# A change to a kernel

A Trainium2 kernel in raw Bass. Each change is traced through the code before it is run; then its result is given, and at the end why.

## The inputs

The reference program's inputs, by name, type and shape:

~~~text
L0_attn_x: float32 [4, 4096, 512]
L0_attn_Wq: float32 [512, 512]
L0_attn_bq: float32 [512]
L0_attn_Wk: float32 [512, 512]
L0_attn_bk: float32 [512]
L0_attn_Wv: float32 [512, 512]
L0_attn_bv: float32 [512]
L0_attn_Wo: float32 [512, 512]
L0_attn_bo: float32 [512]
L0_ffn_weight: float32 [512, 512]
L0_ffn_bias: float32 [512]
~~~

## The kernel

This version passes the check below.

~~~python
from contextlib import ExitStack
import concourse.bass as bass
from concourse import mybir
F32 = mybir.dt.float32
F32R = mybir.dt.float32r
FP8 = mybir.dt.float8e4
ALU = mybir.AluOpType
ACT = mybir.ActivationFunctionType
AX_X = mybir.AxisListType.X
P = 128
NSEQ, LEN, D = 4, 4096, 512
HEADS, DH = 16, 32
G = D // P
HPG = P // DH
TILES = LEN // P
ROWS = NSEQ * P
BLOCK = 32
NBLK = D // BLOCK
FP6_MAX = 7.5
MX_EPS = 1e-30
DEN_EPS = 1e-6
LN_EPS = 1e-5
FP8_SHIFT = 64.0
WORK0, WORK1, DEN, ATT = range(4)
BANK_ORDER = [
    (("k", 0), WORK0), (("o", 3), WORK1), (("xd", 0), ATT), (("k", 1), WORK0), (("k", 2), WORK1),
    (("f", 0), WORK0), (("k", 3), WORK1), (("q", 0), WORK0), (("xd", 1), ATT), (("q", 1), WORK1),
    (("q", 2), WORK0), (("xd", 2), ATT), (("q", 3), WORK1), (("den", 0), DEN), (("f", 1), WORK0),
    (("xd", 3), ATT), (("f", 2), WORK1), (("kn", 0), ATT), (("f", 3), WORK0),
    (("bc", 0), WORK1), (("bc", 1), ATT), (("v", 0), DEN), (("bc", 2), WORK1), (("bc", 3), ATT),
    (("x", 0), WORK0), (("kn", 1), WORK1), (("att", 0), ATT), (("st", 0), WORK0),
    (("v", 1), DEN), (("x", 1), WORK1), (("o", 0), WORK0), (("att", 1), ATT), (("st", 1), WORK1),
    (("kn", 2), WORK0), (("v", 2), DEN), (("x", 2), WORK1), (("o", 1), WORK0), (("att", 2), ATT), (("st", 2), WORK1),
    (("kn", 3), WORK0), (("v", 3), DEN), (("x", 3), WORK1), (("o", 2), WORK0), (("att", 3), ATT), (("st", 3), WORK1),
]
BANK_OF = dict(BANK_ORDER)
STAGES = [stage for stage, _ in BANK_ORDER]
HALVES = 2
HROWS = ROWS // HALVES
SEL_END = (HALVES - 1) * 32 + (G - 1) * HPG
def tile_of(stage):
    name, n = stage
    if name in ("xd", "f") or stage == ("o", 3):
        return -1
    return 1 if name == "x" else 0
def count(tile, n, per=4):
    return tile * per + n + 1
def build(nc, x, wq, wk, wv, wo, wf, bq, bk, bv, bo, bf, consts, out):
    ctx = ExitStack()
    with ctx:
        def sb(name, shape, dt=F32):
            return ctx.enter_context(nc.sbuf_tensor(name, shape, dt))
        def sem(name):
            return ctx.enter_context(nc.semaphore(name))
        w_hi = {m: sb(f"w{m}_hi", [P, G, D], F32R) for m in "qkvof"}
        w_lo = {m: sb(f"w{m}_lo", [P, G, D], F32R) for m in "qkvof"}
        bias_q = sb("bias_q", [P, G])
        bias_k = sb("bias_k", [P, G])
        minus_bias_q = sb("minus_bias_q", [P, G])
        minus_bias_k = sb("minus_bias_k", [P, G])
        bias_v = sb("bias_v", [P, D])
        bias_o = sb("bias_o", [P, D])
        bias_f = sb("bias_f", [P, D])
        ident = sb("ident", [P, P])
        causal = sb("causal", [P, P])
        den_sel = sb("den_sel", [P, SEL_END + P], F32R)
        bc_sel = sb("bc_sel", [P, G, HALVES, P], F32R)
        minus_half = sb("minus_half", [P, 1])
        x_in = sb("x_in", [P, 2, D])
        xn = sb("xn", [P, D])
        xT_hi = sb("xT_hi", [P, G, ROWS], F32R)
        xT_lo = sb("xT_lo", [P, G, ROWS], F32R)
        exp_t = sb("exp_t", [P, 2, ROWS])
        KT = sb("KT", [P, G, ROWS])
        QT = sb("QT", [P, G, ROWS])
        V = sb("V", [P, NSEQ, D])
        kc = sb("kc", [P, G, ROWS])
        carry = sb("carry", [P, G, NSEQ])
        kcq_hi = sb("kcq_hi", [P, 2, ROWS], F32R)
        kcq_lo = sb("kcq_lo", [P, 2, ROWS], F32R)
        rden = sb("rden", [P, HROWS], F32R)
        Kn = sb("Kn", [P, D])
        A = sb("A", [P, HPG, G, P])
        S = sb("S", [P, NSEQ, G, P])
        oT_hi = sb("oT_hi", [P, G, P], F32R)
        oT_lo = sb("oT_lo", [P, G, P], F32R)
        x_res = sb("x_res", [P, NSEQ, D])
        o_buf = sb("o_buf", [P, 2, D])
        q8 = sb("q8", [P, NSEQ, D], FP8)
        amax = sb("amax", [P, NSEQ, NBLK])
        xs = sb("xs", [P, NSEQ, NBLK])
        rxs = sb("rxs", [P, NSEQ, NBLK])
        xd = sb("xd", [P, D])
        xdT_hi1 = sb("xdT_hi1", [P, G, P], F32R)
        xdT_lo1 = sb("xdT_lo1", [P, G, P], F32R)
        xdT_hi = [oT_hi[:], xdT_hi1[:]]
        xdT_lo = [oT_lo[:], xdT_lo1[:]]
        f_buf = sb("f_buf", [P, 2, D])
        F_PLACE = [0, 1, 0, 2]
        f_out = [f_buf[:, 0, :], f_buf[:, 1, :], f_buf[:, 0, :], xd[:]]
        norms = ("x", "o", "r", "f")
        bn = {n: sb(f"bn_{n}", [P, NSEQ, 6]) for n in norms}
        mv = {n: sb(f"mv_{n}", [P, NSEQ, 2]) for n in norms}
        ve = {n: sb(f"ve_{n}", [P, NSEQ]) for n in norms}
        rs = {n: sb(f"rs_{n}", [P, NSEQ]) for n in norms}
        shift = {n: sb(f"shift_{n}", [P, NSEQ]) for n in norms}
        w_amax = sb("w_amax", [P, G * NBLK])
        work = [ctx.enter_context(nc.psum_tensor(f"work{n}", [P, D], F32)) for n in range(2)]
        den_bank = ctx.enter_context(nc.psum_tensor("den_bank", [P, ROWS], F32))
        att_bank_flat = ctx.enter_context(nc.psum_tensor("att_bank", [P, D], F32))
        att_bank = att_bank_flat[:].rearrange("p (g t) -> p g t", g=G)
        score_bank = [ctx.enter_context(nc.psum_tensor(f"score{j}", [P, G, P], F32)) for j in range(HPG)]
        loaded = sem("loaded")
        x_in_loaded = [sem(f"x_in_loaded{n}") for n in range(2)]
        x_res_loaded = [sem(f"x_res_loaded{n}") for n in range(NSEQ)]
        f_place_free = [sem(f"f_place_free{n}") for n in range(3)]
        half_set = sem("half_set")
        w8_set = sem("w8_set")
        passed = sem("passed")
        set_act = sem("set_act")
        set_dve = sem("set_dve")
        set_pe = sem("set_pe")
        x_tr = sem("x_tr")
        k_mm = sem("k_mm")
        q_mm = sem("q_mm")
        v_mm = sem("v_mm")
        den_mm = sem("den_mm")
        bc_mm = sem("bc_mm")
        kn_tr = sem("kn_tr")
        score_mm = sem("score_mm")
        att_mm = sem("att_mm")
        st_mm = sem("st_mm")
        o_mm = sem("o_mm")
        xd_tr = sem("xd_tr")
        f_mm = sem("f_mm")
        xT_hi_set = sem("xT_hi_set")
        k_clamped = sem("k_clamped")
        q_clamped = sem("q_clamped")
        k_act = sem("k_act")
        q_act = sem("q_act")
        exp_done = {m: sem(f"exp_done_{m}") for m in "kq"}
        kcq_hi_set = sem("kcq_hi_set")
        kn_set = sem("kn_set")
        oT_hi_set = sem("oT_hi_set")
        xdT_hi_set = sem("xdT_hi_set")
        seen = {n: sem(f"seen_{n}") for n in norms}
        joined = {n: sem(f"joined_{n}") for n in norms}
        var_set = {n: sem(f"var_set_{n}") for n in norms}
        xn_set = sem("xn_set")
        xT_set = sem("xT_set")
        k_set = sem("k_set")
        scanned = sem("scanned")
        kc_set = sem("kc_set")
        q_set = sem("q_set")
        v_set = sem("v_set")
        den_clamped = sem("den_clamped")
        den_inverted = sem("den_inverted")
        rden_rounded = sem("rden_rounded")
        rden_set = sem("rden_set")
        qn_set = sem("qn_set")
        a_set = sem("a_set")
        oT_set = sem("oT_set")
        s_set = sem("s_set")
        o_biased = sem("o_biased")
        o_normed = sem("o_normed")
        r_normed = sem("r_normed")
        amax_set = sem("amax_set")
        xs_set = sem("xs_set")
        rxs_set = sem("rxs_set")
        q8_set = sem("q8_set")
        xdT_set = sem("xdT_set")
        f_biased = sem("f_biased")
        f_normed = sem("f_normed")
        rs_set = {n: sem(f"rs_set_{n}") for n in norms}
        rstd_set = {n: sem(f"rstd_set_{n}") for n in norms}
        kcq_set = sem("kcq_set")
        kcq_lo_set = sem("kcq_lo_set")
        r_set = sem("r_set")
        xd_set = sem("xd_set")
        out_set = sem("out_set")
        STAGE = {"k": KT, "q": QT, "v": V, "o": kc}
        W_DRAM = {"k": wk, "q": wq, "v": wv, "o": wo}
        N_SETUP = 4 + 1 + 2 + 3 + 2 + 2
        freed = {"x": (xT_set, 4), "k": (k_act, 4), "q": (q_act, 4), "v": (v_set, 4), "bc": (qn_set, 4),
                 "kn": (kn_set, 4), "st": (s_set, 4), "o": (o_biased, 4), "xd": (xdT_set, 4),
                 "f": (f_biased, 4), "att": (oT_set, 4), "den": (den_clamped, 1)}
        def wait_apart(engine, semaphore, value):
            engine.wait_ge(semaphore, value)
            engine.sem_inc(passed, 1)
        def bank(stage):
            return [work[0], work[1], den_bank, att_bank_flat][BANK_OF[stage]]
        def had_before(stage, here, before):
            at = STAGES.index(stage)
            for back in range(1, at + len(STAGES) + 1):
                turns, other = (at - back) // len(STAGES), STAGES[(at - back) % len(STAGES)]
                if BANK_OF[other] == BANK_OF[stage] and tile_of(other) in (before if turns else here):
                    return other, turns
            return None
        block = ctx.enter_context(nc.Block())
        @block.sync
        def _(sp):
            for s in f_place_free:
                sp.sem_inc(s, 16)
            for m in "kqvo":
                sp.dma_start(STAGE[m][:], W_DRAM[m]).then_inc(loaded, 16)
            sp.dma_start(A[:].rearrange("p j g t -> p (j g t)"), wf).then_inc(loaded, 16)
            sp.dma_start(bias_q[:], bq).then_inc(loaded, 16)
            sp.dma_start(bias_k[:], bk).then_inc(loaded, 16)
            for dst, src in ((bias_v, bv), (bias_o, bo), (bias_f, bf)):
                sp.dma_start(dst[:], src.to_broadcast([P, D])).then_inc(loaded, 16)
            sp.dma_start(ident[:], consts[:, 0:P]).then_inc(loaded, 16)
            sp.dma_start(causal[:], consts[:, P:2 * P]).then_inc(loaded, 16)
            sp.dma_start(xd[:, 0:SEL_END + P], consts[:, 2 * P:2 * P + SEL_END + P]).then_inc(loaded, 16)
            sp.dma_start(exp_t[:].rearrange("p u r -> p (u r)"),
                         consts[:, 3 * P + SEL_END:3 * P + SEL_END + HALVES * D]).then_inc(loaded, 16)
            def load_x(tile, b):
                slot = b % 2
                if b >= 2:
                    sp.wait_ge(xn_set, count(tile, b - 2))
                elif not (isinstance(tile, int) and tile == 0):
                    sp.wait_ge(xn_set, count(tile - 1, b + 2))
                sp.dma_start(x_in[:, slot, :], x[b, bass.ts(tile, P), :]).then_inc(x_in_loaded[slot], 16)
            def load_res(tile, b):
                if not (isinstance(tile, int) and tile == 0):
                    sp.wait_ge(out_set, count(tile - 1, b))
                sp.dma_start(x_res[:, b, :], x[b, bass.ts(tile, P), :]).then_inc(x_res_loaded[b], 16)
            def store(tile, b):
                sp.wait_ge(out_set, count(tile, b))
                sp.dma_start(out[b, bass.ts(tile, P), :], f_out[b]).then_inc(f_place_free[F_PLACE[b]], 16)
            def turn(i, prev, cur, nxt):
                if nxt:
                    load_x(i + 1, 0)
                    load_x(i + 1, 1)
                for b in range(NSEQ):
                    if prev:
                        store(i - 1, b)
                    if cur:
                        load_res(i, b)
                    if nxt and b >= 2:
                        load_x(i + 1, b)
            for b in range(NSEQ):
                load_x(0, b)
            turn(0, False, True, True)
            with sp.Fori(1, TILES - 1) as i:
                turn(i, True, True, True)
            turn(TILES - 1, True, True, False)
            turn(TILES, True, False, False)
            for place, s in enumerate(f_place_free):
                sp.wait_ge(s, 16 * (1 + F_PLACE.count(place) * TILES))
        @block.tensor
        def _(pe):
            pe.wait_ge(set_dve, 4)
            for g in range(G):
                if g >= 2:
                    pe.wait_ge(set_dve, 4 + g - 1)
                for c in range(G):
                    last = nc.tensor.transpose(work[g % 2][:, c * P:(c + 1) * P],
                                               A[:, c, g, :], ident[:])
                last.then_inc(set_pe, 1)
            pe.wait_ge(set_dve, 9)
            pe.wait_ge(set_act, 1)
            def take(i, stage, here, before):
                found = had_before(stage, here, before)
                if found is None:
                    return
                other, turns = found
                reader, per = freed[other[0]]
                pe.wait_ge(reader, count(i + turns + tile_of(other), other[1], per))
            def product3(dst, st_hi, st_lo, mv_hi, mv_lo, groups=range(G)):
                for c in groups:
                    nc.tensor.matmul(dst, st_hi(c), mv_hi(c), start=(c == 0), stop=False)
                    nc.tensor.matmul(dst, st_hi(c), mv_lo(c), start=False, stop=False)
                    last = nc.tensor.matmul(dst, st_lo(c), mv_hi(c), start=False, stop=(c == G - 1))
                return last
            def by_feature(m, g):
                cols = slice(g * P, (g + 1) * P)
                return product3(bank((m, g))[:], lambda c: w_hi[m][:, c, cols], lambda c: w_lo[m][:, c, cols],
                                lambda c: xT_hi[:, c, :], lambda c: xT_lo[:, c, :])
            def by_row(m, b, hi, lo, cols, groups=range(G)):
                return product3(bank((m, b))[:], lambda c: hi[:, c, cols], lambda c: lo[:, c, cols],
                                lambda c: w_hi[m][:, c, :], lambda c: w_lo[m][:, c, :], groups)
            def transposes(stage, src):
                for g in range(G):
                    last = nc.tensor.transpose(bank(stage)[:, g * P:(g + 1) * P], src(g), ident[:])
                return last
            def turn(i, here, before):
                prev, cur, nxt = -1 in here, 0 in here, 1 in here
                def k(g):
                    if cur:
                        take(i, ("k", g), here, before)
                        if g == 0:
                            pe.wait_ge(xT_set, count(i, 3))
                        by_feature("k", g).then_inc(k_mm, 1)
                def q(g):
                    if cur:
                        take(i, ("q", g), here, before)
                        by_feature("q", g).then_inc(q_mm, 1)
                def v(b, c):
                    if cur:
                        if c == 0:
                            take(i, ("v", b), here, before)
                        last = by_row("v", b, xT_hi, xT_lo, slice(b * P, (b + 1) * P), [c])
                        if c == G - 1:
                            last.then_inc(v_mm, 1)
                def den(g):
                    if cur:
                        if g == 0:
                            take(i, ("den", 0), here, before)
                        pe.wait_ge(kcq_lo_set, count(i, g))
                        for u in range(HALVES):
                            window = SEL_END - 32 * u - HPG * g
                            sel = den_sel[:, window:window + P]
                            half = slice(u * HROWS, (u + 1) * HROWS)
                            nc.tensor.matmul(den_bank[:, 0:HROWS], sel, kcq_hi[:, g % 2, half],
                                             start=(g == 0 and u == 0), stop=False)
                            last = nc.tensor.matmul(den_bank[:, 0:HROWS], sel, kcq_lo[:, g % 2, half],
                                                    start=False, stop=(g == G - 1 and u == HALVES - 1))
                        last.then_inc(den_mm, 1)
                def bc(g):
                    if cur:
                        take(i, ("bc", g), here, before)
                        if g == 0:
                            pe.wait_ge(rden_set, count(i, 0, 1))
                        for u in range(HALVES):
                            last = nc.tensor.matmul(bank(("bc", g))[:, u * HROWS:(u + 1) * HROWS],
                                                    bc_sel[:, g, u, :], rden[:], start=True, stop=True)
                        last.then_inc(bc_mm, 1)
                def scores(b, g):
                    if cur:
                        cols = slice(b * P, (b + 1) * P)
                        if b == 0:
                            pe.wait_ge(qn_set, count(i, g))
                        for j in range(HPG):
                            rows = slice(j * DH, (j + 1) * DH)
                            if g == 0 and (b > 0 or not isinstance(i, int) or i > 0):
                                pe.wait_ge(a_set, count(i, b * HPG + j, 16) - HPG)
                            last = nc.tensor.matmul(score_bank[j][:, g, :], KT[rows, g, cols], QT[rows, g, cols],
                                                    start=True, stop=True)
                            if g == G - 1:
                                last.then_inc(score_mm, 1)
                def kn(b):
                    if cur:
                        take(i, ("kn", b), here, before)
                        transposes(("kn", b), lambda g: KT[:, g, b * P:(b + 1) * P]).then_inc(kn_tr, 1)
                def attend(b):
                    if cur:
                        pe.wait_ge(a_set, count(i, b * HPG + HPG - 1, 16))
                        pe.wait_ge(v_set, count(i, b))
                        if not isinstance(i, int) or i > 0:
                            pe.wait_ge(s_set, count(i - 1, b))
                        take(i, ("att", b), here, before)
                        for g in range(G):
                            nc.tensor.matmul(att_bank[:, g, :], S[:, b, g, :], QT[:, g, b * P:(b + 1) * P],
                                             start=True, stop=False, skip_group_check=True)
                            for j in range(HPG):
                                feats = slice((g * HPG + j) * DH, (g * HPG + j + 1) * DH)
                                last = nc.tensor.matmul(att_bank[j * DH:(j + 1) * DH, g, :], V[:, b, feats],
                                                        A[:, j, g, :], start=False, stop=True,
                                                        skip_group_check=True)
                        last.then_inc(att_mm, 1)
                def state(b):
                    if cur:
                        take(i, ("st", b), here, before)
                        pe.wait_ge(kn_set, count(i, b))
                        for g in range(G):
                            for j in range(HPG):
                                feats = slice((g * HPG + j) * DH, (g * HPG + j + 1) * DH)
                                last = nc.tensor.matmul(bank(("st", b))[j * DH:(j + 1) * DH, g * DH:(g + 1) * DH],
                                                        Kn[:, feats], V[:, b, feats], start=True, stop=True)
                        last.then_inc(st_mm, 1)
                def x_transposes(b):
                    if nxt:
                        take(i, ("x", b), here, before)
                        pe.wait_ge(xn_set, count(i + 1, b))
                        transposes(("x", b), lambda g: xn[:, g * P:(g + 1) * P]).then_inc(x_tr, 1)
                def o(tile, b):
                    take(i, ("o", b), here, before)
                    pe.wait_ge(oT_set, count(tile, b))
                    by_row("o", b, oT_hi, oT_lo, slice(0, P)).then_inc(o_mm, 1)
                def xd_transposes(b):
                    if prev:
                        take(i, ("xd", b), here, before)
                        pe.wait_ge(xd_set, count(i - 1, b))
                        transposes(("xd", b), lambda g: xd[:, g * P:(g + 1) * P]).then_inc(xd_tr, 1)
                def f(b):
                    if prev:
                        take(i, ("f", b), here, before)
                        pe.wait_ge(xdT_set, count(i - 1, b))
                        by_row("f", b, xdT_hi[b % 2], xdT_lo[b % 2], slice(0, P)).then_inc(f_mm, 1)
                k(0)
                if prev:
                    o(i - 1, 3)
                xd_transposes(0)
                k(1)
                k(2)
                f(0)
                k(3)
                q(0)
                xd_transposes(1)
                q(1)
                q(2)
                xd_transposes(2)
                q(3)
                den(0)
                f(1)
                xd_transposes(3)
                den(1)
                f(2)
                den(2)
                den(3)
                kn(0)
                f(3)
                bc(0)
                bc(1)
                v(0, 0)
                v(0, 1)
                bc(2)
                bc(3)
                scores(0, 0)
                scores(0, 1)
                v(0, 2)
                scores(0, 2)
                scores(0, 3)
                v(0, 3)
                x_transposes(0)
                kn(1)
                attend(0)
                state(0)
                for b in range(1, NSEQ):
                    if b > 1:
                        kn(b)
                    for g in range(G):
                        scores(b, g)
                        v(b, g)
                    x_transposes(b)
                    if cur:
                        o(i, b - 1)
                    attend(b)
                    state(b)
            for b in range(NSEQ):
                found = had_before(("x", b), {1}, set())
                if found:
                    pe.wait_ge(xT_set, count(0, found[0][1]))
                pe.wait_ge(xn_set, count(0, b))
                transposes(("x", b), lambda g: xn[:, g * P:(g + 1) * P]).then_inc(x_tr, 1)
            turn(0, {0, 1}, {1})
            with pe.Fori(1, TILES - 1) as i:
                turn(i, {-1, 0, 1}, {-1, 0, 1})
            turn(TILES - 1, {-1, 0}, {-1, 0, 1})
            turn(TILES, {-1}, {-1, 0})
        @block.scalar
        def _(act):
            act.wait_ge(loaded, 16 * N_SETUP)
            for m in "kqvo":
                nc.scalar.copy(w_hi[m][:], STAGE[m][:])
            nc.scalar.copy(den_sel[:], xd[:, 0:SEL_END + P])
            nc.scalar.copy(bc_sel[:].rearrange("p g u c -> p (g u c)"),
                           exp_t[:].rearrange("p u r -> p (u r)")).then_inc(set_act, 1)
            for g in range(G):
                act.wait_ge(set_pe, g + 1)
                nc.scalar.copy(w_hi["f"][:, g, :], work[g % 2][:]).then_inc(set_act, 1)
            def x_hi(tile, b):
                act.wait_ge(x_tr, count(tile, b))
                nc.scalar.copy(xT_hi[:, :, b * P:(b + 1) * P],
                               bank(("x", b))[:].rearrange("p (g t) -> p g t", g=G)).then_inc(xT_hi_set, 1)
            def norm(tile, n, b, dst, src):
                act.wait_ge(rstd_set[n], count(tile, b))
                return nc.scalar.activation(dst, src, ACT.Identity, bias=shift[n][:, b:b + 1],
                                            scale=rs[n][:, b:b + 1])
            def x_norm(tile, b):
                if b > 0:
                    act.wait_ge(x_tr, count(tile, b - 1))
                elif not (isinstance(tile, int) and tile == 0):
                    act.wait_ge(x_tr, count(tile - 1, 3))
                norm(tile, "x", b, xn[:], x_in[:, b % 2, :]).then_inc(xn_set, 1)
            def feature_map(i, m, g, dst, mm, clamped, done, added):
                bias, minus_bias = {"q": (bias_q, minus_bias_q), "k": (bias_k, minus_bias_k)}[m]
                act.wait_ge(mm, count(i, g))
                if added is not None:
                    act.wait_ge(*added)
                nc.scalar.activation(exp_t[:, g % 2, :], bank((m, g))[:], ACT.Relu, bias=minus_bias[:, g:g + 1],
                                     scale=-1.0).then_inc(clamped, 1)
                nc.scalar.activation(dst[:, g, :], bank((m, g))[:], ACT.Relu, bias=bias[:, g:g + 1]).then_inc(done, 1)
                act.wait_ge(clamped, count(i, g))
                nc.scalar.activation(exp_t[:, g % 2, :], exp_t[:, g % 2, :], ACT.Exp,
                                     scale=-1.0).then_inc(exp_done[m], 1)
            def turn(i, prev, cur, nxt):
                def k(g):
                    if cur:
                        if g >= 2:
                            added = (k_set, count(i, g - 2))
                        elif isinstance(i, int) and i == 0:
                            added = None
                        else:
                            added = (q_set, count(i - 1, g + 2))
                        feature_map(i, "k", g, KT, k_mm, k_clamped, k_act, added)
                def q(g):
                    if cur:
                        added = (q_set, count(i, g - 2)) if g >= 2 else (k_set, count(i, g + 2))
                        feature_map(i, "q", g, QT, q_mm, q_clamped, q_act, added)
                def kcq_high(g):
                    if cur:
                        act.wait_ge(kcq_set, count(i, g))
                        if g >= 2:
                            act.wait_ge(den_mm, count(i, g - 2))
                        nc.scalar.copy(kcq_hi[:, g % 2, :], kc[:, g, :]).then_inc(kcq_hi_set, 1)
                def kn(b):
                    if cur:
                        act.wait_ge(kn_tr, count(i, b))
                        if b == 1:
                            act.wait_ge(st_mm, count(i, 0))
                        nc.scalar.copy(Kn[:], bank(("kn", b))[:]).then_inc(kn_set, 1)
                def o_hi(b):
                    if cur:
                        act.wait_ge(att_mm, count(i, b))
                        nc.scalar.copy(oT_hi[:], att_bank).then_inc(oT_hi_set, 1)
                def o_norm(tile, b):
                    norm(tile, "o", b, o_buf[:, b % 2, :], o_buf[:, b % 2, :]).then_inc(o_normed, 1)
                def r_norm(tile, b):
                    norm(tile, "r", b, o_buf[:, b % 2, :], x_res[:, b, :]).then_inc(r_normed, 1)
                def xd_hi(b):
                    if prev:
                        act.wait_ge(xd_tr, count(i - 1, b))
                        nc.scalar.copy(xdT_hi[b % 2], bank(("xd", b))[:].rearrange("p (g t) -> p g t", g=G)
                                       ).then_inc(xdT_hi_set, 1)
                def f_norm(b):
                    if prev:
                        norm(i - 1, "f", b, f_out[b], f_out[b]).then_inc(f_normed, 1)
                k(0)
                xd_hi(0)
                if prev:
                    r_norm(i - 1, 2)
                k(1)
                if prev:
                    o_norm(i - 1, 3)
                k(2)
                k(3)
                f_norm(0)
                if prev:
                    r_norm(i - 1, 3)
                q(0)
                xd_hi(1)
                q(1)
                kcq_high(0)
                q(2)
                kcq_high(1)
                xd_hi(2)
                q(3)
                kcq_high(2)
                xd_hi(3)
                kcq_high(3)
                f_norm(1)
                kn(0)
                if nxt:
                    x_norm(i + 1, 0)
                f_norm(2)
                if nxt:
                    x_hi(i + 1, 0)
                o_hi(0)
                f_norm(3)
                for b in range(1, NSEQ):
                    kn(b)
                    if nxt:
                        x_norm(i + 1, b)
                    if cur and b >= 2:
                        r_norm(i, b - 2)
                    if nxt:
                        x_hi(i + 1, b)
                    o_hi(b)
                    if cur:
                        o_norm(i, b - 1)
            for b in range(NSEQ):
                x_norm(0, b)
                x_hi(0, b)
            turn(0, False, True, True)
            with act.Fori(1, TILES - 1) as i:
                turn(i, True, True, True)
            turn(TILES - 1, True, True, False)
            turn(TILES, True, False, False)
        @block.vector
        def _(dve):
            nc.vector.memset(S[:], 0.0)
            nc.vector.memset(carry[:], 0.0)
            dve.wait_ge(loaded, 16 * N_SETUP)
            nc.vector.tensor_scalar(minus_bias_q[:], bias_q[:], -1.0, None, ALU.mult)
            nc.vector.tensor_scalar(minus_bias_k[:], bias_k[:], -1.0, None, ALU.mult)
            wf_blocks = A[:].rearrange("p j g t -> p (j g t)").rearrange("p (n k) -> p n k", k=BLOCK)
            w8 = q8[:].rearrange("p b d -> p (b d)").rearrange("p (n k) -> p n k", k=BLOCK)
            wide = [P, G * NBLK, BLOCK]
            nc.vector.tensor_reduce(w_amax[:], wf_blocks, AX_X, ALU.max, apply_absolute_value=True).then_inc(set_dve, 1)
            dve.wait_ge(set_dve, 1)
            ws = xs[:].rearrange("p b n -> p (b n)")
            rws = rxs[:].rearrange("p b n -> p (b n)")
            nc.vector.tensor_scalar(ws, w_amax[:], FP8_SHIFT / FP6_MAX, FP8_SHIFT * MX_EPS,
                                    ALU.mult, ALU.max).then_inc(set_dve, 1)
            dve.wait_ge(set_dve, 2)
            nc.vector.reciprocal(rws, ws).then_inc(set_dve, 1)
            dve.wait_ge(set_dve, 3)
            nc.vector.tensor_tensor(w8, wf_blocks, rws.unsqueeze(2).to_broadcast(wide), ALU.mult,
                                    saturate=False).then_inc(w8_set, 1)
            dve.wait_ge(w8_set, 1)
            nc.vector.tensor_tensor(wf_blocks, w8, ws.unsqueeze(2).to_broadcast(wide), ALU.mult).then_inc(set_dve, 1)
            for g in range(G):
                dve.wait_ge(set_act, 2 + g)
                nc.vector.tensor_tensor(w_lo["f"][:, g, :], work[g % 2][:], w_hi["f"][:, g, :].bitcast(F32),
                                        ALU.subtract).then_inc(set_dve, 1)
            for m in "kqvo":
                last = nc.vector.tensor_tensor(w_lo[m][:], STAGE[m][:], w_hi[m][:].bitcast(F32), ALU.subtract)
            last.then_inc(set_dve, 1)
            def stats(tile, n, b, src):
                nc.vector.bn_stats(bn[n][:, b, :], src).then_inc(seen[n], 1)
                wait_apart(dve, seen[n], count(tile, b))
                nc.vector.bn_aggr(mv[n][:, b, :], bn[n][:, b, :]).then_inc(joined[n], 1)
                dve.wait_ge(joined[n], count(tile, b))
                nc.vector.tensor_scalar(ve[n][:, b:b + 1], mv[n][:, b, 1:2], LN_EPS, None,
                                        ALU.add).then_inc(var_set[n], 1)
            def x_stats(tile, b):
                dve.wait_ge(x_in_loaded[b % 2], 16 * count(tile, b // 2, 2))
                stats(tile, "x", b, x_in[:, b % 2, :])
            def x_lo(tile, b):
                dve.wait_ge(xT_hi_set, count(tile, b))
                cols = slice(b * P, (b + 1) * P)
                nc.vector.tensor_tensor(xT_lo[:, :, cols], bank(("x", b))[:].rearrange("p (g t) -> p g t", g=G),
                                        xT_hi[:, :, cols].bitcast(F32), ALU.subtract).then_inc(xT_set, 1)
            def turn(i, prev, cur, nxt):
                def phi(g, dst, m, done):
                    if cur:
                        dve.wait_ge(exp_done[m], count(i, g))
                        nc.vector.tensor_tensor(dst[:, g, :], exp_t[:, g % 2, :], dst[:, g, :],
                                                ALU.add).then_inc(done, 1)
                def scan(g):
                    if cur:
                        dve.wait_ge(k_set, count(i, g))
                        if isinstance(i, int) and i == 0 and g == 0:
                            dve.wait_ge(set_dve, 9)
                        for b in range(NSEQ):
                            cols = slice(b * P, (b + 1) * P)
                            last = nc.vector.tensor_tensor_scan(kc[:, g, cols], KT[:, g, cols], KT[:, g, cols],
                                                                carry[:, g, b:b + 1], ALU.add, ALU.bypass)
                            last.then_inc(scanned, 1)
                        dve.wait_ge(scanned, count(i, g * NSEQ + 3, 16))
                        nc.vector.tensor_copy(carry[:, g, :], kc[:, g, :].rearrange("p (b t) -> p b t", b=NSEQ)
                                              [:, :, P - 1]).then_inc(kc_set, 1)
                def v_bias(b):
                    if cur:
                        dve.wait_ge(v_mm, count(i, b))
                        nc.vector.tensor_tensor(V[:, b, :], bank(("v", b))[:], bias_v[:], ALU.add).then_inc(v_set, 1)
                def invert():
                    if cur:
                        dve.wait_ge(den_mm, count(i, 3))
                        d = kc[:, 0, 0:HROWS]
                        r = kc[:, 1, 0:HROWS]
                        nc.vector.tensor_scalar(d, den_bank[:, 0:HROWS], DEN_EPS, None, ALU.max).then_inc(den_clamped, 1)
                        dve.wait_ge(den_clamped, count(i, 0, 1))
                        nc.vector.reciprocal(r, d).then_inc(den_inverted, 1)
                        dve.wait_ge(den_inverted, count(i, 0, 1))
                        nc.vector.tensor_copy(rden[:], r).then_inc(rden_rounded, 1)
                        dve.wait_ge(rden_rounded, count(i, 0, 1))
                        nc.vector.tensor_tensor(rden[64:128, :], kc[64:128, 1, 0:HROWS], rden[64:128, :].bitcast(F32),
                                                ALU.subtract).then_inc(rden_set, 1)
                def divide(g):
                    if cur:
                        dve.wait_ge(bc_mm, count(i, g))
                        nc.vector.tensor_tensor(QT[:, g, :], bank(("bc", g))[:], QT[:, g, :],
                                                ALU.mult).then_inc(qn_set, 1)
                def mask(b):
                    if cur:
                        for j in range(HPG):
                            dve.wait_ge(score_mm, count(i, b * HPG + j, 16))
                            nc.vector.tensor_tensor(A[:, j, :, :], score_bank[j][:],
                                                    causal[:].unsqueeze(1).to_broadcast([P, G, P]),
                                                    ALU.mult).then_inc(a_set, 1)
                def o_lo(b):
                    if cur:
                        dve.wait_ge(oT_hi_set, count(i, b))
                        nc.vector.tensor_tensor(oT_lo[:], att_bank, oT_hi[:].bitcast(F32),
                                                ALU.subtract).then_inc(oT_set, 1)
                def add_state(b):
                    if cur:
                        dve.wait_ge(st_mm, count(i, b))
                        for j in range(HPG):
                            rows = slice(j * DH, (j + 1) * DH)
                            last = nc.vector.tensor_tensor(
                                S[rows, b, :, rows], bank(("st", b))[rows, 0:P].rearrange("p (g e) -> p g e", g=G),
                                S[rows, b, :, rows], ALU.add)
                        last.then_inc(s_set, 1)
                def o_bias(tile, b):
                    dve.wait_ge(o_mm, count(tile, b))
                    nc.vector.tensor_tensor(o_buf[:, b % 2, :], bank(("o", b))[:], bias_o[:],
                                            ALU.add).then_inc(o_biased, 1)
                    dve.wait_ge(o_biased, count(tile, b))
                    stats(tile, "o", b, o_buf[:, b % 2, :])
                def r_stats(tile, b):
                    dve.wait_ge(r_set, count(tile, b))
                    stats(tile, "r", b, x_res[:, b, :])
                def quantise(tile, b):
                    z = o_buf[:, b % 2, :]
                    zb = z.rearrange("p (n k) -> p n k", k=BLOCK)
                    dve.wait_ge(r_normed, count(tile, b))
                    nc.vector.tensor_reduce(amax[:, b, :], zb, AX_X, ALU.max,
                                            apply_absolute_value=True).then_inc(amax_set, 1)
                    dve.wait_ge(amax_set, count(tile, b))
                    nc.vector.tensor_scalar(xs[:, b, :], amax[:, b, :], FP8_SHIFT / FP6_MAX, FP8_SHIFT * MX_EPS,
                                            ALU.mult, ALU.max).then_inc(xs_set, 1)
                    dve.wait_ge(xs_set, count(tile, b))
                    nc.vector.reciprocal(rxs[:, b, :], xs[:, b, :]).then_inc(rxs_set, 1)
                    wait_apart(dve, rxs_set, count(tile, b))
                    nc.vector.tensor_tensor(q8[:, b, :].rearrange("p (n k) -> p n k", k=BLOCK), zb,
                                            rxs[:, b, :].unsqueeze(2).to_broadcast([P, NBLK, BLOCK]),
                                            ALU.mult, saturate=False).then_inc(q8_set, 1)
                def xd_lo(b):
                    if prev:
                        dve.wait_ge(xdT_hi_set, count(i - 1, b))
                        nc.vector.tensor_tensor(xdT_lo[b % 2], bank(("xd", b))[:].rearrange("p (g t) -> p g t", g=G),
                                                xdT_hi[b % 2].bitcast(F32), ALU.subtract).then_inc(xdT_set, 1)
                def f_bias(b):
                    if prev:
                        dve.wait_ge(f_mm, count(i - 1, b))
                        if b < 3:
                            stores = (i - 1) * F_PLACE.count(F_PLACE[b]) + b // 2
                            dve.wait_ge(f_place_free[F_PLACE[b]], 16 * (1 + stores))
                        nc.vector.tensor_tensor(f_out[b], bank(("f", b))[:], bias_f[:], ALU.add).then_inc(f_biased, 1)
                def f_stats(b):
                    if prev:
                        dve.wait_ge(f_biased, count(i - 1, b))
                        stats(i - 1, "f", b, f_out[b])
                phi(0, KT, "k", k_set)
                if prev:
                    o_bias(i - 1, 3)
                xd_lo(0)
                phi(1, KT, "k", k_set)
                if prev:
                    quantise(i - 1, 2)
                scan(0)
                phi(2, KT, "k", k_set)
                f_bias(0)
                f_stats(0)
                if prev:
                    r_stats(i - 1, 3)
                scan(1)
                phi(3, KT, "k", k_set)
                scan(2)
                phi(0, QT, "q", q_set)
                if prev:
                    quantise(i - 1, 3)
                xd_lo(1)
                scan(3)
                phi(1, QT, "q", q_set)
                if nxt:
                    x_stats(i + 1, 0)
                phi(2, QT, "q", q_set)
                xd_lo(2)
                phi(3, QT, "q", q_set)
                f_bias(1)
                xd_lo(3)
                f_stats(1)
                f_bias(2)
                invert()
                divide(0)
                divide(1)
                f_stats(2)
                divide(2)
                divide(3)
                f_bias(3)
                for b in range(NSEQ):
                    mask(b)
                    v_bias(b)
                    if nxt:
                        x_lo(i + 1, b)
                    if b == 0:
                        f_stats(3)
                    if cur and b >= 1:
                        o_bias(i, b - 1)
                    if cur and b >= 2:
                        quantise(i, b - 2)
                    o_lo(b)
                    add_state(b)
                    if nxt and b < 3:
                        x_stats(i + 1, b + 1)
                    if cur and b >= 1:
                        r_stats(i, b - 1)
            for b in range(NSEQ):
                x_stats(0, b)
                x_lo(0, b)
            turn(0, False, True, True)
            with dve.Fori(1, TILES - 1) as i:
                turn(i, True, True, True)
            turn(TILES - 1, True, True, False)
            turn(TILES, True, False, False)
        @block.gpsimd
        def _(pool):
            nc.gpsimd.memset(minus_half[:], -0.5).then_inc(half_set, 1)
            pool.wait_ge(half_set, 1)
            def rstd(tile, n, b):
                pool.wait_ge(var_set[n], count(tile, b))
                nc.gpsimd.tensor_tensor(rs[n][:, b:b + 1], ve[n][:, b:b + 1], minus_half[:],
                                        ALU.pow).then_inc(rs_set[n], 1)
                wait_apart(pool, rs_set[n], count(tile, b))
                nc.gpsimd.tensor_scalar(shift[n][:, b:b + 1], mv[n][:, b, 0:1], rs[n][:, b:b + 1], -1.0,
                                        ALU.mult, ALU.mult).then_inc(rstd_set[n], 1)
            def turn(i, prev, cur, nxt):
                def residual(tile, b):
                    pool.wait_ge(x_res_loaded[b], 16 * count(tile, 0, 1))
                    pool.wait_ge(o_normed, count(tile, b))
                    nc.gpsimd.tensor_tensor(x_res[:, b, :], x_res[:, b, :], o_buf[:, b % 2, :],
                                            ALU.add).then_inc(r_set, 1)
                def dequantise(b):
                    if prev:
                        if b > 0:
                            pool.wait_ge(xd_tr, count(i - 1, b - 1))
                        else:
                            pool.wait_ge(f_place_free[2], 16 * i)
                        wait_apart(pool, q8_set, count(i - 1, b))
                        nc.gpsimd.tensor_tensor(xd[:].rearrange("p (n k) -> p n k", k=BLOCK),
                                                q8[:, b, :].rearrange("p (n k) -> p n k", k=BLOCK),
                                                xs[:, b, :].unsqueeze(2).to_broadcast([P, NBLK, BLOCK]),
                                                ALU.mult).then_inc(xd_set, 1)
                def output(b):
                    if prev:
                        pool.wait_ge(f_normed, count(i - 1, b))
                        nc.gpsimd.tensor_tensor(f_out[b], f_out[b], x_res[:, b, :],
                                                ALU.add).then_inc(out_set, 1)
                def kcq(g):
                    if cur:
                        pool.wait_ge(kc_set, count(i, g))
                        pool.wait_ge(q_set, count(i, g))
                        nc.gpsimd.tensor_tensor(kc[:, g, :], kc[:, g, :], QT[:, g, :], ALU.mult).then_inc(kcq_set, 1)
                def kcq_low(g):
                    if cur:
                        pool.wait_ge(kcq_hi_set, count(i, g))
                        nc.gpsimd.tensor_tensor(kcq_lo[:, g % 2, :], kc[:, g, :], kcq_hi[:, g % 2, :].bitcast(F32),
                                                ALU.subtract).then_inc(kcq_lo_set, 1)
                dequantise(0)
                if prev:
                    rstd(i - 1, "r", 2)
                dequantise(1)
                if prev:
                    rstd(i - 1, "o", 3)
                    residual(i - 1, 3)
                    rstd(i - 1, "r", 3)
                    rstd(i - 1, "f", 0)
                    output(0)
                dequantise(2)
                kcq(0)
                kcq_low(0)
                kcq(1)
                kcq_low(1)
                dequantise(3)
                kcq(2)
                kcq_low(2)
                kcq(3)
                kcq_low(3)
                if prev:
                    rstd(i - 1, "f", 1)
                if nxt:
                    rstd(i + 1, "x", 0)
                output(1)
                if prev:
                    rstd(i - 1, "f", 2)
                output(2)
                if prev:
                    rstd(i - 1, "f", 3)
                output(3)
                for b in range(1, NSEQ):
                    if nxt:
                        rstd(i + 1, "x", b)
                    if cur and b >= 2:
                        rstd(i, "r", b - 2)
                    if cur:
                        rstd(i, "o", b - 1)
                        residual(i, b - 1)
            for b in range(NSEQ):
                rstd(0, "x", b)
            turn(0, False, True, True)
            with pool.Fori(1, TILES - 1) as i:
                turn(i, True, True, True)
            turn(TILES - 1, True, True, False)
            turn(TILES, True, False, False)
def shape_constants(np):
    ident = np.eye(P, dtype=np.float32)
    causal = np.triu(np.ones((P, P), np.float32))
    gather = np.zeros((P, SEL_END + P), np.float32)
    spread = np.zeros((P, G, HALVES, P), np.float32)
    for p in range(P):
        for part in (0, 64):
            gather[p, SEL_END + part + p // DH] = 1.0
            for g in range(G):
                for u in range(HALVES):
                    spread[part + 32 * u + g * HPG + p // DH, g, u, p] = 1.0
    return np.concatenate([ident, causal, gather, spread.reshape(P, -1)], axis=1)
def kernel(L0_attn_x, L0_attn_Wq, L0_attn_bq, L0_attn_Wk, L0_attn_bk, L0_attn_Wv, L0_attn_bv,
           L0_attn_Wo, L0_attn_bo, L0_ffn_weight, L0_ffn_bias):
    import numpy as np
    import concourse.bacc as bacc
    from concourse.bass_utils import run_bass_kernel_spmd
    def input_major(w):
        return np.ascontiguousarray(np.asarray(w).T.reshape(G, P, D).transpose(1, 0, 2))
    def row(v):
        return np.asarray(v).reshape(1, D)
    def by_group(v):
        return np.ascontiguousarray(np.asarray(v).reshape(G, P).T)
    arrays = {
        "x": np.ascontiguousarray(L0_attn_x),
        "wq": input_major(L0_attn_Wq), "wk": input_major(L0_attn_Wk),
        "wv": input_major(L0_attn_Wv), "wo": input_major(L0_attn_Wo),
        "wf": np.ascontiguousarray(np.asarray(L0_ffn_weight).reshape(G, P, D).transpose(1, 0, 2).reshape(P, G * D)),
        "bq": by_group(L0_attn_bq), "bk": by_group(L0_attn_bk),
        "bv": row(L0_attn_bv), "bo": row(L0_attn_bo), "bf": row(L0_ffn_bias),
        "consts": shape_constants(np),
    }
    nc = bacc.Bacc("TRN2", target_bir_lowering=False, num_devices=1)
    args = [nc.dram_tensor(f"in_{n}", a.shape, F32, kind="ExternalInput").ap() for n, a in arrays.items()]
    out = nc.dram_tensor("out", (NSEQ, LEN, D), F32, kind="ExternalOutput").ap()
    build(nc, *args, out)
    r = run_bass_kernel_spmd(nc, [{f"in_{n}": a for n, a in arrays.items()}], core_ids=[0])
    return r.results[0]["out"]
~~~

## The check

Each version is built for the chip and then run in the instruction-level simulator with its race detector on. The run must end, and the outputs must be finite and agree with the reference within bounds. A version can fail by a data race, a semaphore race, a deadlock, NaN or inf, wrong values, a read of memory that it has not written, or a refusal by the build. The simulator fills memory that was never written with NaN and refuses most reads of bytes that still belong to an earlier tile. The race detector takes semaphore waits and drains, with what follows from them, as order. Queue order serves between TensorE's matmuls and transposes, except in the row-tile case below; on another engine it does not order a compute instruction's write after an earlier compute instruction's read, whatever the distance. It also counts as data races, when nothing orders them, two engines on one PSUM bank and 32-partition quadrant, reads included; two matmuls from different row tiles of one tiling mode into one bank and quadrant; and two Pool instructions in which different Q7 cores both read or both write the same 16 partitions, the cores being counted from each operand's start partition. A wait on an engine's compute instruction covers its earlier compute instructions. Most reads of SBUF or PSUM bytes last written under another tensor's name are refused, padding included.

## Change 1, to the kernel above

~~~diff
--- before.py
+++ after.py
@@ -153,6 +153,8 @@
         kc_set = sem("kc_set")
         q_set = sem("q_set")
         v_set = sem("v_set")
+        kcq_dve_set = sem("kcq_dve_set")
+        kcq_lo_dve_set = sem("kcq_lo_dve_set")
         den_clamped = sem("den_clamped")
         den_inverted = sem("den_inverted")
         rden_rounded = sem("rden_rounded")
@@ -196,6 +198,15 @@
                 if BANK_OF[other] == BANK_OF[stage] and tile_of(other) in (before if turns else here):
                     return other, turns
             return None
+        def product_wait(i, g):
+            return (kcq_dve_set, count(i, 0, 1)) if g == G - 1 else (kcq_set, count(i, g, G - 1))
+        def low_wait(i, g):
+            return (kcq_lo_dve_set, count(i, 0, 1)) if g == G - 1 else (kcq_lo_set, count(i, g, G - 1))
+        def kcq(ops, g):
+            return ops.tensor_tensor(kc[:, g, :], kc[:, g, :], QT[:, g, :], ALU.mult)
+        def kcq_low(ops, g):
+            return ops.tensor_tensor(kcq_lo[:, g % 2, :], kc[:, g, :], kcq_hi[:, g % 2, :].bitcast(F32),
+                                     ALU.subtract)
         block = ctx.enter_context(nc.Block())
         @block.sync
         def _(sp):
@@ -306,7 +317,7 @@
                     if cur:
                         if g == 0:
                             take(i, ("den", 0), here, before)
-                        pe.wait_ge(kcq_lo_set, count(i, g))
+                        pe.wait_ge(*low_wait(i, g))
                         for u in range(HALVES):
                             window = SEL_END - 32 * u - HPG * g
                             sel = den_sel[:, window:window + P]
@@ -500,7 +511,7 @@
                         feature_map(i, "q", g, QT, q_mm, q_clamped, q_act, added)
                 def kcq_high(g):
                     if cur:
-                        act.wait_ge(kcq_set, count(i, g))
+                        act.wait_ge(*product_wait(i, g))
                         if g >= 2:
                             act.wait_ge(den_mm, count(i, g - 2))
                         nc.scalar.copy(kcq_hi[:, g % 2, :], kc[:, g, :]).then_inc(kcq_hi_set, 1)
@@ -535,10 +546,10 @@
                     o_norm(i - 1, 3)
                 k(2)
                 k(3)
+                q(0)
                 f_norm(0)
                 if prev:
                     r_norm(i - 1, 3)
-                q(0)
                 xd_hi(1)
                 q(1)
                 kcq_high(0)
@@ -547,8 +558,8 @@
                 xd_hi(2)
                 q(3)
                 kcq_high(2)
+                kcq_high(3)
                 xd_hi(3)
-                kcq_high(3)
                 f_norm(1)
                 kn(0)
                 if nxt:
@@ -740,18 +751,25 @@
                 scan(1)
                 phi(3, KT, "k", k_set)
                 scan(2)
+                scan(3)
                 phi(0, QT, "q", q_set)
-                if prev:
-                    quantise(i - 1, 3)
                 xd_lo(1)
-                scan(3)
-                phi(1, QT, "q", q_set)
                 if nxt:
                     x_stats(i + 1, 0)
+                phi(1, QT, "q", q_set)
+                if prev:
+                    quantise(i - 1, 3)
                 phi(2, QT, "q", q_set)
                 xd_lo(2)
                 phi(3, QT, "q", q_set)
+                if cur:
+                    dve.wait_ge(q_set, count(i, 3))
+                    dve.wait_ge(kc_set, count(i, 3))
+                    kcq(nc.vector, 3).then_inc(kcq_dve_set, 1)
                 f_bias(1)
+                if cur:
+                    dve.wait_ge(kcq_hi_set, count(i, 3))
+                    kcq_low(nc.vector, 3).then_inc(kcq_lo_dve_set, 1)
                 xd_lo(3)
                 f_stats(1)
                 f_bias(2)
@@ -820,36 +838,25 @@
                         pool.wait_ge(f_normed, count(i - 1, b))
                         nc.gpsimd.tensor_tensor(f_out[b], f_out[b], x_res[:, b, :],
                                                 ALU.add).then_inc(out_set, 1)
-                def kcq(g):
-                    if cur:
+                dequantise(0)
+                if prev:
+                    rstd(i - 1, "r", 2)
+                dequantise(1)
+                if prev:
+                    rstd(i - 1, "o", 3)
+                    residual(i - 1, 3)
+                    rstd(i - 1, "f", 0)
+                    rstd(i - 1, "r", 3)
+                    output(0)
+                dequantise(2)
+                if cur:
+                    for g in range(G - 1):
                         pool.wait_ge(kc_set, count(i, g))
                         pool.wait_ge(q_set, count(i, g))
-                        nc.gpsimd.tensor_tensor(kc[:, g, :], kc[:, g, :], QT[:, g, :], ALU.mult).then_inc(kcq_set, 1)
-                def kcq_low(g):
-                    if cur:
+                        kcq(nc.gpsimd, g).then_inc(kcq_set, 1)
                         pool.wait_ge(kcq_hi_set, count(i, g))
-                        nc.gpsimd.tensor_tensor(kcq_lo[:, g % 2, :], kc[:, g, :], kcq_hi[:, g % 2, :].bitcast(F32),
-                                                ALU.subtract).then_inc(kcq_lo_set, 1)
-                dequantise(0)
-                if prev:
-                    rstd(i - 1, "r", 2)
-                dequantise(1)
-                if prev:
-                    rstd(i - 1, "o", 3)
-                    residual(i - 1, 3)
-                    rstd(i - 1, "r", 3)
-                    rstd(i - 1, "f", 0)
-                    output(0)
-                dequantise(2)
-                kcq(0)
-                kcq_low(0)
-                kcq(1)
-                kcq_low(1)
+                        kcq_low(nc.gpsimd, g).then_inc(kcq_lo_set, 1)
                 dequantise(3)
-                kcq(2)
-                kcq_low(2)
-                kcq(3)
-                kcq_low(3)
                 if prev:
                     rstd(i - 1, "f", 1)
                 if nxt:
~~~

### Trace

Step 1, the diff in order.
- Two semaphores are added: `kcq_dve_set` and `kcq_lo_dve_set`.
- Helpers `product_wait`, `low_wait`, `kcq` and `kcq_low` are added at build scope. They touch kc, QT, kcq_hi and kcq_lo.
- PE: `den(g)` waits on `low_wait`.
- ACT: `kcq_high` waits on `product_wait`.
- ACT: `q(0)` goes ahead of `f_norm(0)` and `r_norm(3)`. `kcq_high(3)` goes ahead of `xd_hi(3)`.
- DVE: `scan(3)` precedes `phi(0, QT)`, and `x_stats(i+1,0)` precedes `phi(1, QT)`. `quantise(i-1,3)` follows `phi(1, QT)`. Group 3's product and low part are added around `f_bias(1)`.
- Pool: rstd f0 goes before r3. Groups 0 to 2 run in a loop before `dequantise(3)`, and group 3 is gone.

Step 2, counts. Pool increments `kcq_set` and `kcq_lo_set` three times a tile. The waits are `count(i, g, G - 1)` = 3i+g+1, so tile 0 gives 1,2,3, tile 5 gives 16,17,18 and tile 31 gives 94,95,96. The DVE semaphores rise once a tile and are waited at i+1. `kcq_hi_set` still rises four times, and its waits at `count(i, 3)` = 4i+4 match. Does any other wait use the old four-per-tile totals? Only `den`, `kcq_high` and the pool loop touch these semaphores, and `freed` does not name them. Each semaphore has one incrementing engine.

Step 3, names and legality. `kcq` and `kcq_low` are closures in `build`. The pool's local functions of those names are removed, and the DVE turn has none. Operands are SBUF on all 128 partitions, so both inputs start in quadrant 0. An F32R output with a bitcast input is the form `x_lo` uses on DVE. The semaphore total stays below the 256 on the core, of which some are reserved, and no memory is added.

Step 4, DVE product of group 3. It reads kc[3] from the scans, reads QT[3] from `phi(3)`, and overwrites kc[3]. Does DVE need more than queue order? Yes, and it has `dve.wait_ge(q_set, count(i, 3))` and `dve.wait_ge(kc_set, count(i, 3))`. The second also covers the carry copy's read of kc[3] before the overwrite. The pool no longer reads kc[3].

Step 5, DVE low part. It reads kc[3], which the product wrote. `dve.wait_ge(kcq_hi_set, count(i, 3))` follows ACT's `kcq_high(3)`, which waited on `kcq_dve_set` at i+1, so the read-after-write is ordered and kcq_hi[1] is ready. It writes kcq_lo[1], last used by group 1: the pool wrote it and PE `den(1)` read it. ACT's `kcq_high(3)` waits `den_mm` at `count(i, 1)`, and `den(1)` waited on `kcq_lo_set` for g=1. Both old accesses are therefore finished. That same wait protects kcq_hi[1] against the pool's read in `kcq_low(1)`.

Step 6, into the next tile. Pool `kcq_low(1)` of tile i+1 overwrites kcq_lo[1] that DVE wrote and `den(3)` read. Pool first waits `kc_set(i+1,1)`, a DVE increment after `invert`, which waited `den_mm(i,3)`. `den(3)` had waited `kcq_lo_dve_set`. The same route orders scan(3) of i+1 after the DVE low part's read of kc[3]. ACT `kcq_high(0)` and `kcq_high(1)` of i+1 lack a den_mm wait, but their `kcq_set` waits inherit it through the pool and `kc_set`.

Step 7, later writes in the same tile. `divide(3)` overwrites QT[3], read earlier on the same DVE queue. The `kcq_hi_set` wait of step 5 returned through ACT from `kcq_dve_set`, so the order is proven. `divide(0..2)` overwrite what the pool read. `den_mm(3)` implies PE passed `low_wait` for 0, 1 and 2, hence those pool reads are complete. `invert` writes kc[0] and kc[1] under the same cover. ACT's reads of kc precede the `kcq_hi_set` increments that the pool waited on.

Step 8, ACT `q(0)` moved up. It needs q_mm(0) and `k_set(i,2)`. PE `q(0)` takes WORK0 from ("f",0), hence `f_biased(i-1,0)`. DVE does `f_bias(0)` right after `phi(2)`, and f(0) needs only `xd_lo(0)`. None of these needs f_norm(0) or r_norm(3). exp_t[0] is free through k_set(2). The first tile has no prev work, so the order there is plain.

Step 9, could the early part of a middle turn cycle? Pool rstd f0 needs DVE `f_stats(0)`, and r3 needs `r_stats(3)`; DVE issues them in that order. `r_stats(3)` needs residual(3), which needs ACT `o_norm(3)`, issued before `k(2)`. Pool residual(3) precedes both rstds. `output(0)` needs f_norm(0), which waits behind ACT q(0), already shown free. DVE `xd_lo(1)`, now ahead of quantise(3), needs ACT `xd_hi(1)`, behind `r_norm(3)`, which needs rstd r3; its DVE input is already issued. Nothing closes on itself.

Step 10, the risky stretch. Pool `dequantise(3)` now follows `kcq_low(2)`. That needs ACT `kcq_high(2)`, which needs `den_mm(i,0)`. PE runs den(0) before f(1) and xd_transposes(3), so den(0) does not depend on xd_set(3). ACT `kcq_high(3)` needs `den_mm(i,1)`, behind PE f(1) and xd_transposes(3). f(1) needs xdT_set(1) and q_act(2). xd_transposes(3) needs xdT_set(2) and xd_set(3). `xd_lo(2)` precedes `phi(3, QT)` on DVE, and its partner xd_hi(2) precedes ACT q(3). xd_set(3) needs q8_set(3) from quantise(3), also earlier on DVE. So when DVE blocks on kcq_hi_set(3), everything behind it has already been issued. Does PE den(1) need ACT xd_hi(3), now later? It does not; the next f(2) uses buffer 0, and kn(0) is the first to take ATT from xd3, after den(3).

Step 11, `f_bias(1)` sits between the two DVE additions. It waits f_mm(1) and the store of tile i-2, both independent of kcq_low(3). PE den(3) waits for DVE's low part, which is ahead of `f_bias(2)` and `invert`.

Step 12, `x_stats(i+1,0)` moved up. Its load waited `xn_set(i,2)`, which also puts earlier reads of the x statistics behind it. SP reaches this load after turn i-1's stores, whose outputs come in turn i-1. Pool `kcq(1)` needs q_set(1) behind it, with no return edge to this load. quantise(3) rewrites q8[3] and xs[3] after the previous turn's `xd_lo(3)`, which followed the pool's read.

Step 13, xdT buffers. xd_hi(3) writes xdT_hi[1], which f(1) reads; xd_tr(3) is later than f(1) on PE, so its wait covers f(1). PSUM turns follow the unchanged PE order, and every `take` still names the last reader.

Step 14, ends. The last turn has cur false: the additions are under `if cur`, and the pool loop too. Turn 31 has nxt false and only drops x work. Scan(3) of tile 0 follows the `set_dve` 9 wait in scan(0), so the setup data in kc is already consumed.

Step 15, weighing. No fault was found. The riskiest new access is DVE's write of kcq_lo[1] while `den(1)` may read it. It is closed by `dve.wait_ge(kcq_hi_set, count(i, 3))` together with ACT's `act.wait_ge(den_mm, count(i, g - 2))`. The forecast is a pass, with the remaining doubt on a missed cycle among the reordered queues.

Verdict before the run: it passes the check (chance of passing: 93 in 100).

### Result

The version passed the check.

## Why change 1 passed

A near version failed with a semaphore race:

~~~text
SemaphoreRace: Activation (I-2267) waits for semaphore $185 kcq_set >= 3, which can be met by Pool (I-3724) (incremented it to 3) and also by DVE (I-2734) (incremented it to 4): on hardware the wait may pass after either.
~~~

From that version to this one:

~~~diff
--- before.py
+++ after.py
@@ -154,4 +154,6 @@
         q_set = sem("q_set")
         v_set = sem("v_set")
+        kcq_dve_set = sem("kcq_dve_set")
+        kcq_lo_dve_set = sem("kcq_lo_dve_set")
         den_clamped = sem("den_clamped")
         den_inverted = sem("den_inverted")
@@ -197,14 +199,13 @@
                     return other, turns
             return None
-        def kcq(i, cur, engine, ops, g):
-            if cur:
-                engine.wait_ge(kc_set, count(i, g))
-                engine.wait_ge(q_set, count(i, g))
-                ops.tensor_tensor(kc[:, g, :], kc[:, g, :], QT[:, g, :], ALU.mult).then_inc(kcq_set, 1)
-        def kcq_low(i, cur, engine, ops, g):
-            if cur:
-                engine.wait_ge(kcq_hi_set, count(i, g))
-                ops.tensor_tensor(kcq_lo[:, g % 2, :], kc[:, g, :], kcq_hi[:, g % 2, :].bitcast(F32),
-                                  ALU.subtract).then_inc(kcq_lo_set, 1)
+        def product_wait(i, g):
+            return (kcq_dve_set, count(i, 0, 1)) if g == G - 1 else (kcq_set, count(i, g, G - 1))
+        def low_wait(i, g):
+            return (kcq_lo_dve_set, count(i, 0, 1)) if g == G - 1 else (kcq_lo_set, count(i, g, G - 1))
+        def kcq(ops, g):
+            return ops.tensor_tensor(kc[:, g, :], kc[:, g, :], QT[:, g, :], ALU.mult)
+        def kcq_low(ops, g):
+            return ops.tensor_tensor(kcq_lo[:, g % 2, :], kc[:, g, :], kcq_hi[:, g % 2, :].bitcast(F32),
+                                     ALU.subtract)
         block = ctx.enter_context(nc.Block())
         @block.sync
@@ -317,5 +318,5 @@
                         if g == 0:
                             take(i, ("den", 0), here, before)
-                        pe.wait_ge(kcq_lo_set, count(i, g))
+                        pe.wait_ge(*low_wait(i, g))
                         for u in range(HALVES):
                             window = SEL_END - 32 * u - HPG * g
@@ -511,5 +512,5 @@
                 def kcq_high(g):
                     if cur:
-                        act.wait_ge(kcq_set, count(i, g))
+                        act.wait_ge(*product_wait(i, g))
                         if g >= 2:
                             act.wait_ge(den_mm, count(i, g - 2))
@@ -762,7 +763,12 @@
                 xd_lo(2)
                 phi(3, QT, "q", q_set)
-                kcq(i, cur, dve, nc.vector, 3)
+                if cur:
+                    dve.wait_ge(q_set, count(i, 3))
+                    dve.wait_ge(kc_set, count(i, 3))
+                    kcq(nc.vector, 3).then_inc(kcq_dve_set, 1)
                 f_bias(1)
-                kcq_low(i, cur, dve, nc.vector, 3)
+                if cur:
+                    dve.wait_ge(kcq_hi_set, count(i, 3))
+                    kcq_low(nc.vector, 3).then_inc(kcq_lo_dve_set, 1)
                 xd_lo(3)
                 f_stats(1)
@@ -844,10 +850,11 @@
                     output(0)
                 dequantise(2)
-                kcq(i, cur, pool, nc.gpsimd, 0)
-                kcq_low(i, cur, pool, nc.gpsimd, 0)
-                kcq(i, cur, pool, nc.gpsimd, 1)
-                kcq_low(i, cur, pool, nc.gpsimd, 1)
-                kcq(i, cur, pool, nc.gpsimd, 2)
-                kcq_low(i, cur, pool, nc.gpsimd, 2)
+                if cur:
+                    for g in range(G - 1):
+                        pool.wait_ge(kc_set, count(i, g))
+                        pool.wait_ge(q_set, count(i, g))
+                        kcq(nc.gpsimd, g).then_inc(kcq_set, 1)
+                        pool.wait_ge(kcq_hi_set, count(i, g))
+                        kcq_low(nc.gpsimd, g).then_inc(kcq_lo_set, 1)
                 dequantise(3)
                 if prev:
~~~

The easiest place to break was the count ACT reads before `kcq_high(g)`. Products 0 to 2 come from Pool and product 3 from DVE. DVE's product 3 waits only for `q_set` and `kc_set`, both DVE increments. Nothing holds it until Pool's product 2 is done.

In the near version both engines incremented `kcq_set`. ACT's wait for 3, product 2 of tile 0, could therefore be met after Pool's increment or DVE's, as the message says. If DVE were first, the count could reach 3 with only products 0, 1 and 3 complete, and `kcq_high(2)` could read an unfinished kc[2]. That data outcome was not run.

Here `product_wait` sends g = 3 to `kcq_dve_set` at i+1 and the others to `kcq_set` at 3i+g+1. Pool alone increments `kcq_set` and DVE alone increments `kcq_dve_set`, so each value has one meaning. `low_wait` does the same for PE's wait in `den`; the message names only `kcq_set`, so the low-part race is likely and not run. In the passing kernel before the change, Pool made all four products in order.

The deciding rule, that one wait must not be satisfiable by different unordered increments, comes from the message; the check's description only lists a semaphore race among the failures.

On a chip. No chip run of this version is shown, and a pass in the simulator leaves that open.

The trace in hindsight. The forecast was right. Step 2 decided it: Pool's three increments a tile match 3i+g+1 (94, 95, 96 in tile 31), and each of these semaphores has one incrementing engine. Steps 4 to 7 close the data hazards.

Step 8 is false where it says "f(0) needs only `xd_lo(0)`". `take` also waits for ("k", 1), the previous WORK0 stage, through `k_act`. ACT issues `k(1)` before `q(0)`, so the conclusion stands.

The pass settles, for the simulator, step 15's doubt about a missed cycle. The trace rested on no left-out line.

To carry over. When part of a loop's work moves to another engine, check whether both engines increment one semaphore without order between them; if so, a waiter's count that different unordered increments can meet no longer tells which item is done, and after a split into separate semaphores each wait's multiplier must match its own engine's increments per tile.
